# A change to a kernel

A Trainium2 kernel in raw Bass. Each change is traced through the code before it is run; then its result is given, and at the end why.

## The inputs

From the reference program:

~~~python
kernel_name = 'mk_lm_tower_d1_tok_ids256_r4_4aa2df'
~~~

The reference program's inputs, by name, type and shape:

~~~text
x: int32 [128, 128]
L0_tok_spans0: int32 [1024, 4]
L0_tok_spans1: int32 [1024, 4]
L0_tok_spans2: int32 [1024, 4]
L0_tok_emb_table: float32 [8000, 192]
L0_tok_w_down: float32 [192, 64]
L0_tok_b_down: float32 [64]
L0_tok_wc1: float32 [64, 256]
L0_tok_bc1: float32 [256]
L0_tok_wc2: float32 [256, 64]
L0_tok_bc2: float32 [64]
L0_attn_time_w: float32 [512]
L0_attn_time_mix_k: float32 [1, 1, 64]
L0_attn_time_mix_v: float32 [1, 1, 64]
L0_attn_time_mix_r: float32 [1, 1, 64]
L0_attn_Wk: float32 [64, 64]
L0_attn_Wv: float32 [64, 64]
L0_attn_Wr: float32 [64, 64]
L0_attn_Wo: float32 [64, 64]
L0_ffn_Wq_pk: float32 [64, 512]
L0_ffn_pk_keys: float32 [2, 64, 8, 32]
L0_ffn_Wq: float32 [64, 512]
L0_ffn_keys_table: float32 [32768, 64]
L0_ffn_values_table: float32 [32768, 64]
L0_ffn_Wo: float32 [512, 64]
~~~

## The kernel

This version passes the check below. Parts that the changes do not touch are left out, as marked.

~~~python
from contextlib import ExitStack
import concourse.bass as bass
from concourse import mybir
import numpy as np
F32 = mybir.dt.float32
BF16 = mybir.dt.bfloat16
I32 = mybir.dt.int32
U32 = mybir.dt.uint32
U16 = mybir.dt.uint16
ALU = mybir.AluOpType
ACT = mybir.ActivationFunctionType
AX = mybir.AxisListType
P = 128
B, T, C = 128, 128, 64
N_TOK = B * T
VOCAB, D_EMB = 8000, 192
N_SPAN, SPAN, ROUNDS = 1024, 4, 3
PAD = -100.0
EPS = 1e-5
HEADS, KEYS, TOPK = 8, 64, 16
NUM_KV = KEYS * KEYS
D_KEY = 32
TIME_LEN = 512
NEG = -3.0e38
MASKED = -1.0e30
BLOCK = 4
BT = BLOCK * T
DENSE, PICKED = 6, 2
UNITS = (B // BLOCK) * DENSE
CI, CJ = 16, 8
NI, NJ = KEYS // CI, KEYS // CJ
CHUNKS = NI * NJ
SLOTS = 2 * CHUNKS
HALF = CHUNKS // 2
PER = CHUNKS * DENSE // BLOCK
PSN, LOOK, PDN, LAG = 2, 2, 2, 2
ED, WD = 4, 6
ATT_GROUPS = 4
ATT_SLOTS = (9, 22, 35, 48)
SIDE0_ROWS, SIDE1_ROWS = 4 * CI, 4 * CJ
ROWS = SIDE0_ROWS + SIDE1_ROWS
SIDE_ROWS = 4 * KEYS
LOAD_HALF = 16 * (NI + NJ // 2 + 1)
TABLES = 16 * (DENSE * 2 * NJ * NI + 2 * PICKED)
CODE = 32
GROUP = P // TOPK
TILES = T // GROUP
GATHERS = PICKED * TILES
LUMP = 16
GROUPS = GATHERS // LUMP
RELAY = PICKED * T
FOLDS = ((25, 25), (12, 13), (6, 7), (3, 4), (2, 2), (1, 1))
FOLD_SLOTS = (14, 15, 15, 16, 16, 16)
XOR_SLOTS = (2, 4, 6, 7, 8, 9, 19, 20, 23, 24, 27, 28)
PAIR_SLOTS = (10, 29, 30, 31, 32, 33)
TREE = 11
ROW_GROUPS = DENSE // 2
STAIR_STEPS = HEADS // 2 + 3
TOPK_STEPS = HEADS + 3
NEWTON = 3
def gather_slot(n):
    return (38, 48, 58, 68)[n // 8] + n % 8
def chunk_of(s):
    return None if s % 4 == 3 else 3 * (s // 4) + s % 4
RUNS = [TOPK // (a + 1) for a in range(TOPK)]
STARTS = [sum(RUNS[:a]) for a in range(TOPK)]
PAIRS = sum(RUNS)
def wait(eng, sem, value):
    if isinstance(value, int) and value <= 0:
        return
    eng.wait_ge(sem, value)
def tower(nc, x, spans0, spans1, spans2, emb_table, w_down, b_down, wc1, bc1, wc2, bc2,
          time_w, mix_k, mix_v, mix_r, Wk, Wv, Wr, Wo, Wq_pk, pk_keys, Wq, keys_table,
          values_table, Wo_ffn, out):
    ctx = ExitStack()
    with ctx:
        def sb(name, shape, dt):
            return ctx.enter_context(nc.sbuf_tensor(name, shape, dt))
        def pb(name):
            return ctx.enter_context(nc.psum_tensor(name, [P, 512], F32))
        def sem(name):
            return ctx.enter_context(nc.semaphore(name))
        def dram(name, shape, dt):
            return nc.dram_tensor(name, shape, dt, kind="Internal").ap()
        buf_d = dram("buf_d", (N_TOK, C), F32)
        tgt_d = dram("tgt_d", (ROUNDS, N_SPAN), F32)
        tw_d = dram("tw_d", (2, T), F32)
        tab_d = dram("tab_d", (DENSE, P, CHUNKS, P), F32)
        pick_d = [dram(f"pick_d{g}", (NUM_KV, P), F32) for g in range(PICKED)]
        rows_d = dram("rows_d", (UNITS, 2 * SIDE_ROWS, BT), BF16)
        kv_d = dram("kv_d", (B // BLOCK * HEADS, P, BT), F32)
        h1_d = dram("h1_d", (B, T, C), F32)
        xn_d = dram("xn_d", (B, C, T), F32)
        scratch_s = sb("scratch_s", [P, 2 * CHUNKS * BT // 2], F32)
        table_s = sb("table_s", [P, CHUNKS * P], F32)
        hot_s = sb("hot_s", [P, 2 * DENSE * KEYS * TOPK // 2], F32)
        parts_s = sb("parts_s", [P, DENSE * 2 * SIDE_ROWS // 2], F32)
        rowsT_s = sb("rowsT_s", [P, 4 * DENSE * P // 2], F32)
        combo = scratch_s[:, 0:8192].bitcast(BF16).rearrange("p (c t) -> p c t", c=CHUNKS)
        picks = scratch_s[:, 8192:8192 + GATHERS * P].rearrange("p (g n d) -> p g n d", g=PICKED, n=TILES)
        table = table_s[:, :].rearrange("p (c d) -> p c d", c=CHUNKS)
        hot = hot_s[:, :].bitcast(U16).rearrange("p (s h i a) -> p s h i a", s=2, h=DENSE, i=KEYS)
        parts = parts_s[:, :].bitcast(BF16)
        parts0 = parts.rearrange("p (h s r) -> p h s r", h=DENSE, s=2)[:, :, 0, :].rearrange(
            "p h (g q i) -> p h g q i", g=NI, q=4)
        parts1 = parts.rearrange("p (h s r) -> p h s r", h=DENSE, s=2)[:, :, 1, :].rearrange(
            "p h (g q i) -> p h g q i", g=NJ, q=4)
        rowsT = rowsT_s[:, :].bitcast(BF16)
        emb_t = scratch_s[:, 0:4 * 4 * D_EMB].rearrange("p (k j d) -> p k j d", k=4, j=4)
        meanT = scratch_s[:, 3072:3072 + 1024]
        eT1 = scratch_s[:, 4096:4096 + 4 * P]
        eT2 = scratch_s[:, 5120:5120 + 4 * P]
        same = scratch_s[:, 6144:6144 + 1024]
        junk = scratch_s[:, 7168:7168 + 1024]
        src_t = scratch_s[:, 8192:8192 + 2048].rearrange("p (g s d) -> p g s d", g=8, s=SPAN)
        mean_t = scratch_s[:, 10240:10240 + 512].rearrange("p (g d) -> p g d", g=8)
        hidT = scratch_s[:, 11776:11776 + 2048].rearrange("p (m n) -> p m n", m=2)
        comp_t = scratch_s[:, 13824:13824 + 512].rearrange("p (g d) -> p g d", g=8)
        tgt_row = hot_s[:, 0:ROUNDS * N_SPAN].rearrange("p (r n) -> p r n", r=ROUNDS)
        later = hot_s[:, 3072:3072 + 1024]
        id_f = sb("id_f", [P, P], F32)
        id_b = sb("id_b", [P, P], BF16)
        flip = scratch_s[:, 14336:14336 + P]
        triT = sb("triT", [P, P], F32)
        toepT = sb("toepT", [P, P], F32)
        toep_raw = scratch_s[:, 14464:14464 + P]
        toep_mid = scratch_s[:, 14592:14592 + P]
        causal = sb("causal", [P, P], F32)
        sel_s = sb("sel_s", [ROWS, P], BF16)
# ... lines 130 to 133 left out
        pick_t = sb("pick_t", [P, GROUP], F32)
        pick_n = sb("pick_n", [P, TILES], F32)
        pick_p = sb("pick_p", [P, GROUP], F32)
        fence_t = sb("fence_t", [P, 4], F32)
# ... lines 138 to 169 left out
        E = sb("E", [P, ED, BT], F32)
        W = sb("W", [P, WD, BT], F32)
# ... lines 172 to 176 left out
        rstd = sb("rstd", [P, 1], F32)
        vareps = sb("vareps", [P, 1], F32)
        lnv = sb("lnv", [P, 1], F32)
        guess = sb("guess", [P, 1], F32)
        newt = sb("newt", [P, 2], F32)
        xn2 = sb("xn2", [P, 2, C], F32)
        xxT = sb("xxT", [P, T], F32)
        k_e = sb("k_e", [P, C], F32)
        k_c = sb("k_c", [P, C], F32)
        kv_t = sb("kv_t", [P, C], F32)
        e_r = sb("e_r", [P, C], F32)
        den = sb("den", [P, C], F32)
        rden = sb("rden", [P, C], F32)
        rwkv = sb("rwkv", [P, C], F32)
        rwT = sb("rwT", [C, T], F32)
        h1 = sb("h1", [P, C], F32)
        xn = sb("xn", [P, C], F32)
        xnT = sb("xnT", [C, T], F32)
        sim = sb("sim", [P, 2, HEADS, KEYS], F32)
        simr = sb("simr", [P, 2, HEADS, KEYS], F32)
        top = sb("top", [P, 2, HEADS, TOPK], F32)
        idx = sb("idx", [P, 2, HEADS, TOPK], U16)
        code = sb("code", [P, 2, DENSE, TOPK], U16)
        idx1_up = sb("idx1_up", [P, PICKED, TOPK], U16)
        pair_key = sb("pair_key", [P, PICKED, PAIRS], U16)
        pair_rep = sb("pair_rep", [P, PICKED, PAIRS, TOPK], U16)
        pair_hot = sb("pair_hot", [P, PICKED, PAIRS, TOPK], U16)
        place = sb("place", [P, PICKED, TOPK], U16)
        cand = sb("cand", [P, HEADS, PAIRS], F32)
        candr = sb("candr", [P, HEADS, PAIRS], F32)
        picked = cand[:, 0:DENSE]
        best = sb("best", [P, HEADS, TOPK], F32)
        ebest = sb("ebest", [P, HEADS, TOPK], F32)
        zsum = sb("zsum", [P, HEADS], F32)
        rz = sb("rz", [P, PICKED], F32)
        lnz0 = sb("lnz0", [P, DENSE], F32)
        zinv = sb("zinv", [P, DENSE], F32)
        zrel = sb("zrel", [P, DENSE], F32)
        lnz = sb("lnz", [P, DENSE], F32)
        shift0 = sb("shift0", [P, DENSE], F32)
        count = sb("count", [P, DENSE, TOPK], F32)
        resid = sb("resid", [P, 2, DENSE, KEYS], F32)
        vals = sb("vals", [P, 2, PICKED, TOPK], F32)
        spread = sb("spread", [P, 2 * PICKED, GROUP, TOPK], F32)
        gidx = sb("gidx", [P, 2, GATHERS], U32)
        gweight = sb("gweight", [P, 2, GATHERS, GROUP], F32)
        kv_c = sb("kv_c", [P, HEADS, T], F32)
        xnT_c = sb("xnT_c", [C, T], F32)
        h1_c = sb("h1_c", [P, C], F32)
        qT = sb("qT", [C, HEADS, T], F32)
        att = sb("att", [P, 2, T], F32)
        attT = sb("attT", [P, HEADS, T], F32)
        vo = sb("vo", [P, HEADS, C], F32)
        nmax = sb("nmax", [P, 2], F32)
        asum = sb("asum", [P, 2], F32)
        rsum = sb("rsum", [P, 2], F32)
        res = sb("res", [P, C], F32)
        banks = [pb(f"ps_{n}") for n in range(PSN + PDN)]
        PS, PD = banks[:PSN], banks[PSN:]
        PO = pb("ps_o")
        XA = pb("ps_a")
        XC = pb("ps_c")
        GO = pb("ps_g")
        PG, PH = [PS[0], GO], PD
        XO = PO
        XAb = XA[:, :].bitcast(BF16)
        names = """loads_w loads_p loads_q loads_x loads_sp emb_in0 emb_in1 emb_in2 emb_in3 emb_tr
        emb_c1 emb_c2 emb_mm emb_out consts ids_ok sp_ok span_ok tw_w tw_in tgt_w
        tgt_in dup_ok buf_w src_in0 src_in1 masked summed mean_ok mean_tr mean_c hid_mm hid_ok comp_mm
        comp_ok scat_ok prep_step pk_tr pk_c pk_step pk_ok mix_ok toep_tr toep_c toep_mm toep_ok pick_c
        tab_w combo_in0 combo_in1 scores_ready test_ready exp_ready weights_ready pv_done kv_ready kv_w
        h0_in norm_step ve_ok lnv_ok guess_ok newton rstd_ok xn2_ok xn2_tr xxT_ok kvr_mm kclip_ok
        er_ok k_ok kv_ok scan_mm den_step rwkv_ok rw_tr rwT_ok proj_mm h1_ok xn_ok xn_tr xnT_ok h1_w xn_w
        sim_mm sim_ok topk_step up_ok cand_ok pair_ok rep_ok stair_step gap_ok
        count_step eexp_ok code_step z_ok rz_ok weight_ok lnz0_ok zinv_ok shift_step
        shifted_ok high_ok resid_ok mid_ok low_ok hot_ok tree_step
        pair_eq pair_mul fold_step spread_ok relay_mm gidx_ok gweight_ok order_ok gmm gkv_ok gkv_w
        rows_tr rows_c rows_w c_in q_mm q_ok
        att_mm vo_mm vo_ok masked_ok nmax_ok aexp_ok rsum_ok att_ok att_tr attT_ok o_mm res_ok out_w
        fence_v""".split()
        names += [f"pick{g}_in{hf}" for g in range(PICKED) for hf in range(2)]
        S = {n: sem(n) for n in names}
        block = ctx.enter_context(nc.Block())
        sp_src = [s.rearrange("(p g) s -> p g s", g=8) for s in (spans0, spans1, spans2)]
        keys_v = keys_table[0:DENSE * NUM_KV].rearrange("(h g j i2 i) d -> h j i g i2 d", h=DENSE, g=NJ, j=CJ, i2=NI)
        vals_v = values_table[0:DENSE * NUM_KV].rearrange("(h g j i2 i) d -> h j i g i2 d", h=DENSE, g=NJ, j=CJ, i2=NI)
        @block.sync
        def _(sp):
            sp.dma_start(ids_i, x).then_inc(S["loads_x"], 16)
            for r in range(ROUNDS):
                sp.dma_start(sp_i[:, r], sp_src[r]).then_inc(S["loads_sp"], 16)
            sp.dma_start(wd1, w_down[0:P, :]).then_inc(S["loads_w"], 16)
            sp.dma_start(wd2[0:C], w_down[P:D_EMB, :]).then_inc(S["loads_w"], 16)
            sp.dma_start(wd2[C:C + 1], b_down[None, :]).then_inc(S["loads_w"], 16)
            sp.dma_start(wc1_t[0:C], wc1).then_inc(S["loads_p"], 16)
            sp.dma_start(wc1_t[C:C + 1], bc1[None, :]).then_inc(S["loads_p"], 16)
            sp.dma_start(wc2_t, wc2.rearrange("(m k) n -> k m n", m=2)).then_inc(S["loads_p"], 16)
            sp.dma_start(bc2_t[0:1], bc2[None, :]).then_inc(S["loads_p"], 16)
            for lo in (0, C):
                for n, w in enumerate((Wk, Wv, Wr)):
                    sp.dma_start(w_mix[lo:lo + C, n * C:(n + 1) * C], w).then_inc(S["loads_q"], 16)
                for n, m in enumerate((mix_k, mix_v, mix_r)):
                    with nc.allow_non_contiguous_dma(reason="64 channel weights, once"):
                        sp.dma_start(mixes[lo:lo + C, n:n + 1], m.rearrange("a b c -> (a b) c").rearrange(
                            "a c -> c a")).then_inc(S["loads_q"], 16)
            sp.dma_start(wo_a[:, :], Wo).then_inc(S["loads_q"], 16)
            sp.dma_start(wq_t[:, :], Wq).then_inc(S["loads_q"], 16)
            sp.dma_start(wo_f[C:P], Wo_ffn.rearrange("(h d) n -> d h n", h=HEADS)).then_inc(S["loads_q"], 16)
            sp.dma_start(pkq[0:C], Wq_pk).then_inc(S["loads_q"], 16)
            for p_ in range(2):
                sp.dma_start(keys_t[0:C, p_ * 256:(p_ + 1) * 256],
                             pk_keys[p_].rearrange("k h d -> k (h d)")).then_inc(S["loads_q"], 16)
            sp.dma_start(tw_d[0:1, :], time_w[None, TIME_LEN - T:]).then_inc(S["tw_w"], 16)
            sp.wait_ge(S["consts"], 17)
            sp.dma_start(tw_d[1:2, :], junk[0:1, 0:T]).then_inc(S["tw_w"], 16)
            sp.wait_ge(S["tw_w"], 32)
            tw_rows = bass.AP(tensor=tw_d.tensor, offset=0, ap=[[1, P], [1, P]])
            sp.dma_start(toep_raw, tw_rows).then_inc(S["tw_in"], 16)
            sp.wait_ge(S["sp_ok"], 1)
            for r in range(ROUNDS):
                sp.dma_start(tgt_d[r].rearrange("(p g) -> p g", g=8), tg_f[:, r]).then_inc(S["tgt_w"], 16)
            sp.wait_ge(S["tgt_w"], 16 * ROUNDS)
            for r in range(ROUNDS):
                sp.dma_start(tgt_row[:, r], tgt_d[r:r + 1, :].to_broadcast([P, N_SPAN])).then_inc(
                    S["tgt_in"], 16)
            def order_tables(lo, hi):
                with sp.Fori(lo, hi) as h:
                    for kv, tab in enumerate((keys_v, vals_v)):
                        for j in range(CJ):
                            for i2 in range(NI):
                                sp.dma_start(
                                    tab_d[h, j * CI:(j + 1) * CI].rearrange(
                                        "i (g i2) d -> i g i2 d", i2=NI)[:, :, i2, kv * C:(kv + 1) * C],
                                    tab[h, j, :, :, i2, :]).then_inc(S["tab_w"], 16)
            for hf in range(2):
                sp.wait_ge(S["emb_out"], (P // 8) * (hf + 1))
                sp.dma_start(buf_d.rearrange("(p j) d -> p (j d)", p=P)[:, hf * 4096:(hf + 1) * 4096],
                             rowbufs[hf]).then_inc(S["buf_w"], 16)
            for g in range(PICKED):
                for kv, tab in enumerate((keys_table, values_table)):
                    sp.dma_start(pick_d[g][:, kv * C:(kv + 1) * C],
                                 tab[(DENSE + g) * NUM_KV:(DENSE + g + 1) * NUM_KV, :]).then_inc(S["tab_w"], 16)
            order_tables(0, DENSE)
            def snap(value):
                return value if isinstance(value, int) else sp.snap(value)
            def load_half(u, head, k, done, rows):
                wait(sp, S["pv_done"], done)
                sp.dma_start(table[:, k * HALF:(k + 1) * HALF], tab_d[head, :, k * HALF:(k + 1) * HALF, :]).then_inc(
                    S[f"combo_in{k}"], 16)
                if k == 0:
                    sp.wait_ge(S["rows_w"], rows)
                for g in range(NI):
                    src = rows_d[u, g * SIDE0_ROWS:(g + 1) * SIDE0_ROWS, :]
                    dst = combo[0:SIDE0_ROWS].rearrange("p (gj gi) t -> p gj gi t", gi=NI)[
                        :, k * (NJ // 2):(k + 1) * (NJ // 2), g, :]
                    sp.dma_start(dst, src[:, None, :].to_broadcast([SIDE0_ROWS, NJ // 2, BT])).then_inc(
                        S[f"combo_in{k}"], 16)
                for g in range(k * (NJ // 2), (k + 1) * (NJ // 2)):
                    src = rows_d[u, SIDE_ROWS + g * SIDE1_ROWS:SIDE_ROWS + (g + 1) * SIDE1_ROWS, :]
                    sp.dma_start(combo[SIDE0_ROWS:ROWS, g * NI:(g + 1) * NI, :],
                                 src[:, None, :].to_broadcast([SIDE1_ROWS, NI, BT])).then_inc(
                        S[f"combo_in{k}"], 16)
            def store_unit(m, x):
                if isinstance(m, int):
                    at = 4 * m - m % 2 + x
                else:
                    at = sp.snap(4 * m - m % 2 + x)
                sp.wait_ge(S["kv_ready"], 3 * m + x + 1)
                sp.dma_start(kv_d[bass.ds(at, 1)].rearrange("a p t -> (a p) t"), kv_out[:, :]).then_inc(S["kv_w"], 16)
            def load_next(q, par, m, w, rows):
                x, k = (3 * par + 1 + q) // 2, (par + 1 + q) % 2
                pair, x = (m + 1, 0) if x == 3 else (m, x)
                load_half(snap(3 * pair + x), snap(pair % 2 * 3 + x), k, PER * w + HALF * q, rows)
            def window(t, par, m, F, Tl, Gp, Bb, Ld, Cc, first=False, opening=False, last=False):
# ... lines 351 to 364 left out
                if F:
                    sp.wait_ge(S["h1_ok"], b + 1)
                    nb = snap((b + 1) % B)
                    sp.dma_start(h0[:, :], buf_d[bass.ds(nb * T, T), :]).then_inc(S["h0_in"], 16)
                    sp.dma_start(h1_d[bass.ds(b, 1)].rearrange("a t c -> (a t) c"), h1[:, :]).then_inc(S["h1_w"], 16)
                if Bb and par == 1:
# ... lines 371 to 388 left out
                if Ld:
                    at, full = snap(t - 8), snap(16 * (t - 7))
                    if Cc:
                        groups = snap(ATT_GROUPS * (t - 8))
                        sp.wait_ge(S["att_mm"], groups)
                    for stored in ("h1_w", "xn_w", "gkv_w"):
                        sp.wait_ge(S[stored], full)
                    sp.dma_start(xnT_c[:, :], xn_d[bass.ds(at, 1)].rearrange("a c t -> (a c) t")).then_inc(S["c_in"], 16)
                    sp.wait_ge(S["kv_w"], 48 * m if Bb else 16 * UNITS)
                    sp.dma_start(kv_c[:, :, :], kv_d[bass.ds((tb - 2) * HEADS, HEADS), :, bass.ds(tq * T, T)].rearrange(
# ... lines 399 to 402 left out
                if Ld:
                    sp.dma_start(h1_c[:, :], h1_d[bass.ds(at, 1)].rearrange("a t c -> (a t) c")).then_inc(S["c_in"], 16)
                if last:
                    store_unit(m, 2)
# ... lines 407 to 414 left out
        @block.gpsimd
        def _(pool):
            g = nc.gpsimd
            cs = S["consts"]
            g.memset(id_f[:, :], 0.0).then_inc(cs, 1)
            g.memset(id_b[:, :], 0.0).then_inc(cs, 1)
            g.memset(flip, 0.0).then_inc(cs, 1)
            g.memset(triT[:, :], 1.0).then_inc(cs, 1)
            g.memset(causal[:, :], 0.0).then_inc(cs, 1)
            g.memset(sel_s[:, :], 0.0).then_inc(cs, 1)
            g.memset(sel_d[:, :], 0.0).then_inc(cs, 1)
            g.memset(order_p[:, :], 0.0).then_inc(cs, 1)
            g.memset(junk[:, 0:T], 0.0).then_inc(cs, 1)
            g.memset(ones_r, 1.0).then_inc(cs, 1)
            g.memset(xxT[:, :], 0.0).then_inc(cs, 1)
            for n, m in enumerate((eT2[C:C + 1], meanT[C:C + 1])):
                pool.wait_ge(cs, 11 + n)
                g.memset(m, 1.0).then_inc(cs, 1)
            pool.wait_ge(cs, 13)
            g.iota(key_code[:, :, :], [[CODE, KEYS], [0, TOPK]], base=0, channel_multiplier=0,
                   allow_small_or_imprecise_dtypes=True).then_inc(cs, 1)
            g.iota(pair_no[:, :, :], [[1, PAIRS], [0, TOPK]], base=0, channel_multiplier=0,
                   allow_small_or_imprecise_dtypes=True).then_inc(cs, 1)
            g.iota(rank_no[:, :], [[1, TOPK]], base=0, channel_multiplier=0,
                   allow_small_or_imprecise_dtypes=True).then_inc(cs, 1)
            g.iota(later, [[1, N_SPAN]], base=0, channel_multiplier=-8,
                   allow_small_or_imprecise_dtypes=True).then_inc(cs, 1)
            pool.wait_ge(cs, 17)
            for m, base, step, op, fill in ((id_f[:, :], 0, -1, ALU.not_equal, 1.0),
                                            (id_b[:, :], 0, -1, ALU.not_equal, 1.0),
                                            (flip, -(P - 1), 1, ALU.not_equal, 1.0)):
                g.affine_select(out=m, in_=m, pattern=[[step, P]], compare_op=op, fill=fill, base=base,
                                channel_multiplier=1).then_inc(cs, 1)
            g.affine_select(out=triT[:, :], in_=triT[:, :], pattern=[[1, P]], compare_op=ALU.is_ge,
                            fill=0.0, base=0, channel_multiplier=-1).then_inc(cs, 1)
            g.affine_select(out=causal[:, :], in_=causal[:, :], pattern=[[-1, P]], compare_op=ALU.is_ge,
                            fill=MASKED, base=0, channel_multiplier=1).then_inc(cs, 1)
            n = 22
            for m, s0, s1 in ((sel_s, (0, CI, 2 * CI), (SIDE0_ROWS, SIDE0_ROWS + CJ, SIDE0_ROWS + 2 * CJ)),
                              (sel_d, (3 * CI,), (SIDE0_ROWS + 3 * CJ,))):
                v = m[:, :].rearrange("r (j i) -> r j i", i=CI)
                for base, pat in [(s, [[0, CJ], [-1, CI]]) for s in s0] + [(s, [[-1, CJ], [0, CI]]) for s in s1]:
                    pool.wait_ge(cs, n)
                    g.affine_select(out=v, in_=v, pattern=pat, compare_op=ALU.not_equal, fill=1.0,
                                    base=-base, channel_multiplier=1).then_inc(cs, 1)
                    n += 1
            pool.wait_ge(S["ids_ok"], 1)
            for n in range(P // 4):
                wait(pool, S["emb_tr"], n - 3)
                for j in range(4):
                    g.indirect_dma_start(emb_t[:, n % 4, j, :], None, emb_table,
                                         bass.IndirectOffsetOnAxis(ids_u[:, 4 * n + j:4 * n + j + 1], 0)).then_inc(
                        S[f"emb_in{n % 4}"], 16)
            pool.wait_ge(S["buf_w"], 32)
            pool.wait_ge(S["span_ok"], 1)
            for r in range(ROUNDS):
                if r:
                    pool.wait_ge(S["scat_ok"], 128 * r)
                    pool.wait_ge(S["summed"], 4 * r)
                for m in range(8):
                    for s in range(SPAN):
                        g.indirect_dma_start(src_t[:, m, s, :], None, buf_d,
                                             bass.IndirectOffsetOnAxis(sp_u[:, r, m, s:s + 1], 0)).then_inc(
                            S[f"src_in{m // 4}"], 16)
                pool.wait_ge(S["dup_ok"], 1)
                for hf in range(2):
                    pool.wait_ge(S[f"src_in{hf}"], 16 * 16 * (r + 1))
                for m in range(8):
                    if m % 4 == 0:
                        pool.wait_ge(S["comp_ok"], 2 * r + m // 4 + 1)
                    g.indirect_dma_start(buf_d, bass.IndirectOffsetOnAxis(tg_u[:, r, m:m + 1], 0),
                                         comp_t[:, m, :], None, bounds_check=N_TOK - 1,
                                         oob_is_err=False).then_inc(S["scat_ok"], 16)
            pool.wait_ge(S["tab_w"], TABLES)
            def window(t, par, m, F, Tl, Gp, Bb, Ld, Cc, first=False, opening=False, last=False):
                if not Tl:
                    return
                pool.wait_ge(S["gidx_ok"], t + 1)
                for q in range(GROUPS):
                    h, first = q // (GROUPS // PICKED), q % (GROUPS // PICKED) * LUMP
                    if q:
                        hb, nb = (q * LUMP - 1) // TILES, (q * LUMP - 1) % TILES
                        pool.wait_ge(S[f"pick{hb}_in{nb // 8}"], 128 * t + 16 * (nb % 8 + 1))
                    wait(pool, S["order_ok"], GROUPS * (t - 1) + q + 1)
                    if first == 0:
                        wait(pool, S["gmm"], PICKED * (t - 1) + h + 1)
                    g.tensor_tensor(order_p[:, q:q + 1], order_p[:, GROUPS:], order_p[:, GROUPS:], ALU.add).then_inc(
                        S["order_ok"], 1)
                    for n in range(first, first + LUMP):
                        at = h * TILES + n
                        g.indirect_dma_start(picks[:, h, n, :], None, pick_d[h],
                                             bass.IndirectOffsetOnAxis(gidx[:, par, at:at + 1], 0)).then_inc(
                            S[f"pick{h}_in{n // 8}"], 16)
            run_windows(pool, window)
        @block.tensor
        def _(pe):
            mm, tr = nc.tensor.matmul, nc.tensor.transpose
            def fence(column):
                mm(column, id_b[:, :], id_b[:, 0:1], start=True, stop=True)
            pe.wait_ge(S["consts"], 30)
            pe.wait_ge(S["loads_w"], 48)
            pe.wait_ge(S["loads_q"], 18 * 16)
            for k in range(4):
                tr(PG[0][:, k * C:(k + 1) * C], pkq[0:C, k * P:(k + 1) * P], id_f[0:C, 0:C])
                last = tr(PG[1][:, k * C:(k + 1) * C], keys_t[0:C, k * P:(k + 1) * P], id_f[0:C, 0:C])
            last.then_inc(S["pk_tr"], 1)
            pe.wait_ge(S["pk_c"], 2)
            for n in range(2 * HEADS):
                wait(pe, S["pk_step"], n)
                k, r = n // 4, (n % 4) * D_KEY
                last = mm(PD[n // HEADS][0:C, (n % HEADS) * KEYS:(n % HEADS + 1) * KEYS],
                          pkqT[r:r + D_KEY, k, :], keysT[r:r + D_KEY, k, :], start=True, stop=True)
                last.then_inc(S["pk_step"], 1)
            pe.wait_ge(S["tw_in"], 16)
            tr(PO[:, 0:P], toep_raw, id_f[:, :]).then_inc(S["toep_tr"], 1)
            pe.wait_ge(S["toep_c"], 1)
            mm(PO[:, P:2 * P], toep_mid, flip, start=True, stop=True).then_inc(S["toep_mm"], 1)
            with pe.Fori(0, P // 16) as i:
                for k in range(4):
                    n = 4 * i + k
                    pe.wait_ge(S[f"emb_in{k}"], 64 * (i + 1))
                    for j in range(4):
                        tr(PS[0][:, j * P:(j + 1) * P], emb_t[:, k, j, 0:P], id_f[:, :])
                        last = tr(PD[0][0:C, j * P:(j + 1) * P], emb_t[:, k, j, P:D_EMB], id_f[:, :])
                    last.then_inc(S["emb_tr"], 1)
                    pe.wait_ge(S["emb_c1"], n + 1)
                    pe.wait_ge(S["emb_c2"], n + 1)
                    for j in range(4):
                        mm(XA[:, j * C:(j + 1) * C], eT1[:, j * P:(j + 1) * P], wd1, start=True, stop=False)
                        last = mm(XA[:, j * C:(j + 1) * C], eT2[0:C + 1, j * P:(j + 1) * P],
                                  wd2[0:C + 1], start=False, stop=True)
                    last.then_inc(S["emb_mm"], 1)
                    pe.wait_ge(S["emb_out"], n + 1)
            pe.wait_ge(S["loads_p"], 64)
            pe.wait_ge(S["pk_ok"], 2)
            pe.wait_ge(S["toep_ok"], 1)
            for n in range(2 * ROUNDS):
                hf, first = n % 2, 4 * (n % 2)
                pe.wait_ge(S["mean_ok"], n + 1)
                for m in range(4):
                    last = tr((XA, XC)[hf][0:C, m * P:(m + 1) * P], mean_t[:, first + m, :], id_f[:, :])
                last.then_inc(S["mean_tr"], 1)
                pe.wait_ge(S["mean_c"], n + 1)
                for m in range(2):
                    mm((PG, PH)[m][hf][:, :], wc1_t[0:C + 1, m * P:(m + 1) * P],
                       meanT[0:C + 1, hf * 512:(hf + 1) * 512], start=True, stop=True).then_inc(S["hid_mm"], 1)
                pe.wait_ge(S["hid_ok"], 2 * (n + 1))
                wait(pe, S["comp_ok"], n)
                for m in range(first, first + 4):
                    o = XO[:, m * C:(m + 1) * C]
                    for k in range(2):
                        mm(o, hidT[:, k, m * P:(m + 1) * P], wc2_t[:, k, :], start=k == 0, stop=False)
                    last = mm(o, ones_r[0:1, :], bc2_t[0:1, :], start=False, stop=True)
                last.then_inc(S["comp_mm"], 1)
            pe.wait_ge(S["comp_ok"], 2 * ROUNDS)
            pe.wait_ge(S["pick_c"], 3)
            def unit_of(j, par, m):
                return 3 * m + (3 * par + j // HALF) // 2
            def place_of(j, par):
                return (par + j // HALF) % 2 * HALF + j % HALF
            def chunk_scores(j, w, par, m):
                if j >= PER:
                    w, j, m, par = w + 1, j - PER, m + par, 1 - par
                c = place_of(j, par)
                if j % HALF == 0:
                    pe.wait_ge(S[f"combo_in{c // HALF}"], LOAD_HALF * (unit_of(j, par, m) + 1))
                wait(pe, S["exp_ready"], PER * w + j - PSN + 1)
                mm(PS[j % PSN][:, :], sel_s[:, :], combo[0:ROWS, c, :], start=True, stop=True).then_inc(
                    S["scores_ready"], 1)
            def chunk_test(j, w, par):
                wait(pe, S["weights_ready"], PER * w + j - PDN + 1)
                mm(PD[j % PDN][:, :], sel_d[:, :], combo[0:ROWS, place_of(j, par), :], start=True, stop=True).then_inc(
                    S["test_ready"], 1)
            def chunk_sum(j, w, par, m):
                if j < 0:
                    w, j, m, par = w - 1, j + PER, m - (1 - par), 1 - par
                c = place_of(j, par)
                if c == 0:
                    wait(pe, S["kv_ready"], unit_of(j, par, m))
                pe.wait_ge(S["weights_ready"], PER * w + j + 1)
                mm(PO[:, :], table[:, c, :], W[:, j % WD, :], start=c == 0, stop=c == CHUNKS - 1).then_inc(
                    S["pv_done"], 1)
            def gathered(s, t, b, par):
                for n in range(GATHERS):
                    if gather_slot(n) != (s if t is b else s + SLOTS):
                        continue
                    h, at = n // TILES, n % TILES
                    if n == 0:
                        pe.wait_ge(S["gweight_ok"], b + 1)
                        wait(pe, S["gkv_ok"], b)
                    if at % 8 == 0:
                        pe.wait_ge(S[f"pick{h}_in{at // 8}"], 128 * (b + 1))
                        fence(GO[:, n * GROUP:n * GROUP + 1])
                    ins = mm(GO[:, n * GROUP:(n + 1) * GROUP], picks[:, h, at, :], gweight[:, par, n, :],
                             start=True, stop=True)
                    if at == TILES - 1:
                        ins.then_inc(S["gmm"], 1)
            def front(s, b):
                if s == 0:
                    pe.wait_ge(S["xn2_ok"], b + 1)
                    wait(pe, S["sim_ok"], 2 * b)
                    wait(pe, S["rows_c"], ROW_GROUPS * (b - 1))
                    fence(XA[:, 0:1])
                    tr(XA[:, 0:P], xn2[:, :, :].rearrange("p a c -> p (a c)"), id_f[:, :]).then_inc(S["xn2_tr"], 1)
                if s == 4:
                    pe.wait_ge(S["xxT_ok"], 2 * (b + 1))
                    mm(XA[:, 0:3 * C], xxT[:, :], w_mix[:, :], start=True, stop=True).then_inc(S["kvr_mm"], 1)
                if s == 11:
                    pe.wait_ge(S["k_ok"], b + 1)
                    pe.wait_ge(S["kv_ok"], b + 1)
                    mm(XA[:, 192:256], triT[:, :], k_e[:, :], start=True, stop=True)
                    mm(XA[:, 256:320], toepT[:, :], kv_t[:, :], start=True, stop=True).then_inc(S["scan_mm"], 1)
                if s == 17:
                    pe.wait_ge(S["rwkv_ok"], b + 1)
                    fence(XA[:, 320:321])
                    tr(XA[0:C, 320:448], rwkv[:, :], id_f[:, :]).then_inc(S["rw_tr"], 1)
                if s == 21:
                    pe.wait_ge(S["rwT_ok"], b + 1)
                    fence(XA[:, 448:449])
                    mm(XA[:, 448:512], rwT[:, :], wo_a[:, :], start=True, stop=True).then_inc(S["proj_mm"], 1)
                if s == 32:
                    pe.wait_ge(S["xn_ok"], b + 1)
                    fence(XA[:, 0:1])
                    tr(XA[0:C, 0:P], xn[:, :], id_f[:, :]).then_inc(S["xn_tr"], 1)
                if s == 34:
                    pe.wait_ge(S["xnT_ok"], b + 1)
                    fence(XA[:, 0:1])
                    mm(XA[:, :], xnT[:, :], pk_m[:, 0:512], start=True, stop=True).then_inc(S["sim_mm"], 1)
                if s == 36:
                    pe.wait_ge(S["sim_ok"], 2 * b + 1)
                    fence(XA[:, 0:1])
                    mm(XA[:, :], xnT[:, :], pk_m[:, 512:1024], start=True, stop=True).then_inc(S["sim_mm"], 1)
            def tail(s, t, F):
                if s == 19:
                    pe.wait_ge(S["spread_ok"], t + 1)
                    wait(pe, S["gkv_ok"], t)
                    fence(GO[:, RELAY:RELAY + 1])
                    for q in range(2 * PICKED):
                        last = mm(GO[:, RELAY + q * TILES:RELAY + (q + 1) * TILES],
                                  spread[:, q].rearrange("p a k -> p (a k)"), pick_n[:, :], start=True, stop=True)
                    last.then_inc(S["relay_mm"], 1)
                if s in (40, 42, 44):
                    n = (s - 40) // 2
                    if n == 0:
                        pe.wait_ge(S["tree_step"], TREE * (t + 1))
                        pe.wait_ge(S["low_ok"], 2 * (t + 1))
                        if F:
                            pe.wait_ge(S["sim_ok"], 2 * t + 4)
                    else:
                        pe.wait_ge(S["rows_c"], ROW_GROUPS * t + n)
                    fence(XA[:, 0:1])
                    for j in range(8):
                        m = 8 * n + j
                        last = tr(XAb[:, j * P:(j + 1) * P], parts[:, m * P:(m + 1) * P], id_b[:, :])
                    last.then_inc(S["rows_tr"], 1)
            def attend(s, c):
                for q, at in ((0, 1), (1, 5)):
                    if s == at:
                        if q == 0:
                            pe.wait_ge(S["c_in"], 48 * (c + 1))
                            wait(pe, S["res_ok"], c)
                        else:
                            pe.wait_ge(S["q_ok"], 2 * c + 1)
                        fence(XC[:, 0:1])
                        for h in range(4):
                            last = mm(XC[0:C, h * T:(h + 1) * T], wq_t[:, (4 * q + h) * C:(4 * q + h + 1) * C],
                                      xnT_c[:, :], start=True, stop=True)
                        last.then_inc(S["q_mm"], 1)
                for hg, base in enumerate(ATT_SLOTS):
                    n = ATT_GROUPS * c + hg
                    if s == base - 1:
                        if hg == 0:
# ... lines 687 to 744 left out
        def _(act):
# ... lines 746 to 755 left out
            a(toepT[:, :], PO[:, P:2 * P], ACT.Copy).then_inc(S["toep_ok"], 1)
            for hf in range(2):
                with act.Fori(0, P // 32) as i:
                    for k in range(4):
                        n = 4 * i + k
                        act.wait_ge(S["emb_tr"], n + P // 8 * hf + 1)
                        a(eT1, PS[0][:, :], ACT.Copy).then_inc(S["emb_c1"], 1)
                        act.wait_ge(S["emb_mm"], n + P // 8 * hf + 1)
                        a(rowbufs[hf][:, bass.ds(n * 4 * C, 4 * C)], XA[:, 0:4 * C], ACT.Copy).then_inc(
                            S["emb_out"], 1)
            for n in range(2 * ROUNDS):
                hf = n % 2
                act.wait_ge(S["mean_tr"], n + 1)
                a(meanT[0:C, hf * 512:(hf + 1) * 512], (XA, XC)[hf][0:C, :], ACT.Copy).then_inc(S["mean_c"], 1)
                for m in range(2):
                    act.wait_ge(S["hid_mm"], 2 * n + m + 1)
                    a(hidT[:, m, hf * 512:(hf + 1) * 512], (PG, PH)[m][hf][:, :], ACT.Gelu_apprx_tanh).then_inc(
                        S["hid_ok"], 1)
            nc.scalar.preload_act_table_set("natural_log_exp_and_others")
            def chunk_exp(j, w):
                if j >= PER:
                    w, j = w + 1, j - PER
                act.wait_ge(S["scores_ready"], PER * w + j + 1)
                wait(act, S["weights_ready"], PER * w + j - ED + 1)
                a(E[:, j % ED, :], PS[j % PSN][:, :], ACT.Exp).then_inc(S["exp_ready"], 1)
            def unit_out(u):
                act.wait_ge(S["pv_done"], CHUNKS * (u + 1))
                wait(act, S["kv_w"], 16 * u)
                a(kv_out[:, :], PO[:, :], ACT.Copy).then_inc(S["kv_ready"], 1)
            def gather_out(t):
                act.wait_ge(S["gmm"], PICKED * t)
                wait(act, S["gkv_w"], 16 * (t - 1))
                a(kv_g[:, :, :], GO[:, 0:RELAY].rearrange("p (h t) -> p h t", h=PICKED), ACT.Copy).then_inc(S["gkv_ok"], 1)
            def root(n):
                a(lnv[:, :], vareps[:, :], ACT.Ln).then_inc(S["lnv_ok"], 1)
                act.wait_ge(S["lnv_ok"], n + 1)
                a(guess[:, :], lnv[:, :], ACT.Exp, scale=-0.5).then_inc(S["guess_ok"], 1)
            def early(s, b):
                if s == 58:
                    act.wait_ge(S["ve_ok"], 2 * b + 1)
                    root(2 * b)
            def front(s, b):
# ... lines 798 to 811 left out
                if s == 33:
                    act.wait_ge(S["xn_tr"], b + 1)
                    wait(act, S["xn_w"], 16 * b)
                    a(xnT[:, :], XA[0:C, 0:P], ACT.Copy).then_inc(S["xnT_ok"], 1)
                for side, at in ((0, 35), (1, 37)):
                    if s == at:
                        act.wait_ge(S["sim_mm"], 2 * b + side + 1)
                        wait(act, S["shifted_ok"], 2 * b)
# ... lines 820 to 851 left out
            def attend(s, c):
                for q, at in ((0, 3), (1, 7)):
                    if s == at:
                        act.wait_ge(S["q_mm"], 2 * c + q + 1)
                        a(qT[:, 4 * q:4 * q + 4, :], XC[0:C, :].rearrange("p (h t) -> p h t", h=4), ACT.Copy).then_inc(
# ... lines 857 to 909 left out
        def _(dve):
# ... lines 911 to 913 left out
            def fence(chain):
                v.tensor_copy(fence_t[:, chain:chain + 1], fence_t[:, 3:4])
            prep_n = [0]
            def step(ins):
                prep_n[0] += 1
                ins.then_inc(S["prep_step"], 1)
                dve.wait_ge(S["prep_step"], prep_n[0])
            def from_end(f, n, size):
                step(v.tensor_scalar(n, f, 0.0, float(size), ALU.is_lt, ALU.mult))
                step(v.tensor_tensor(f, f, n, ALU.add))
# ... lines 924 to 945 left out
            dve.wait_ge(S["consts"], 30)
            grid = id_f[:, :].rearrange("p (n a) -> p n a", n=TILES)
            v.tensor_reduce(pick_t[:, :], grid.rearrange("p n a -> p a n"), AX.X, ALU.add).then_inc(S["pick_c"], 1)
            v.tensor_reduce(pick_n[:, :], grid, AX.X, ALU.add).then_inc(S["pick_c"], 1)
# ... lines 950 to 969 left out
            for n in range(2 * ROUNDS):
                r, hf = n // 2, n % 2
                g = slice(4 * hf, 4 * hf + 4)
                src, mean = src_t[:, g], mean_t[:, g]
                dve.wait_ge(S[f"src_in{hf}"], 16 * 16 * (r + 1))
                v.tensor_tensor(src, src, sp_m[:, r, g, :, None].to_broadcast([P, 4, SPAN, C]),
                                ALU.mult).then_inc(S["masked"], 1)
# ... lines 977 to 984 left out
                wait(dve, S["scat_ok"], 128 * r)
                v.tensor_copy(comp_t[:, g], XO[:, hf * 256:(hf + 1) * 256].rearrange(
                    "p (g d) -> p g d", g=4)).then_inc(S["comp_ok"], 1)
            dve.wait_ge(S["pick_c"], 3)
            def chunk_mask(j, w):
                dve.wait_ge(S["exp_ready"], PER * w + j + 1)
                dve.wait_ge(S["test_ready"], PER * w + j + 1)
                wait(dve, S["pv_done"], PER * w + j - WD + 1)
                v.scalar_tensor_tensor(W[:, j % WD, :], PD[j % PDN][:, :], float(TOPK), E[:, j % ED, :],
                                       op0=ALU.is_lt, op1=ALU.mult).then_inc(S["weights_ready"], 1)
            def newton(k, n):
                if k == 0:
                    dve.wait_ge(S["guess_ok"], n + 1)
                    v.tensor_scalar(newt[:, 0:1], vareps[:, :], guess[:, :], guess[:, :], ALU.mult,
                                    ALU.mult).then_inc(S["newton"], 1)
                if k == 1:
                    dve.wait_ge(S["newton"], 2 * n + 1)
                    v.tensor_scalar(newt[:, 1:2], newt[:, 0:1], -0.5, 1.5, ALU.mult, ALU.add).then_inc(
                        S["newton"], 1)
                if k == 2:
                    dve.wait_ge(S["newton"], 2 * n + 2)
                    v.tensor_scalar(rstd[:, :], newt[:, 1:2], guess[:, :], None, ALU.mult).then_inc(S["rstd_ok"], 1)
# ... lines 1007 to 1155 left out
            def tail(s, t, par):
# ... lines 1157 to 1190 left out
                if s == 14:
                    dve.wait_ge(S["rz_ok"], t + 1)
                    v.tensor_tensor(vals[:, 1], ebest[:, DENSE:HEADS], rz[:, :, None].to_broadcast(
                        [P, PICKED, TOPK]), ALU.mult).then_inc(S["weight_ok"], 1)
                for at, (n, off) in enumerate(FOLDS):
                    if s != FOLD_SLOTS[at]:
                        continue
                    if at == 0:
                        dve.wait_ge(S["pair_mul"], t + 1)
                    else:
                        dve.wait_ge(S["fold_step"], len(FOLDS) * t + at)
                    to = pair_hot[:, :, 0:n] if at < len(FOLDS) - 1 else vals[:, 0, :, None, :]
                    v.tensor_tensor(to, pair_hot[:, :, 0:n], pair_hot[:, :, off:off + n], ALU.add).then_inc(
                        S["fold_step"], 1)
# ... lines 1205 to 1320 left out
def run_windows(eng, window):
    window(-1, 1, -3, True, False, False, False, False, False)
    window(0, 0, -2, True, True, False, False, False, False)
    for t in (1, 2):
        window(t, t % 2, (t - 4) // 2, True, True, True, False, False, False)
    window(3, 1, -1, True, True, True, False, False, False, first=True)
    window(4, 0, 0, True, True, True, True, False, False, opening=True)
    for t in (5, 6, 7):
        window(t, t % 2, (t - 4) // 2, True, True, True, True, False, False)
    window(8, 0, 2, True, True, True, True, True, False)
    with eng.Fori(4, B // 2 - 1) as i:
        window(2 * i + 1, 1, i - 2, True, True, True, True, True, True)
        window(2 * i + 2, 0, i - 1, True, True, True, True, True, True)
    window(B - 1, 1, B // 2 - 3, False, True, True, True, True, True)
    window(B, 0, B // 2 - 2, False, False, True, True, True, True)
    window(B + 1, 1, B // 2 - 2, False, False, False, True, True, True)
    window(B + 2, 0, B // 2 - 1, False, False, False, True, True, True)
    window(B + 3, 1, B // 2 - 1, False, False, False, True, True, True, last=True)
    with eng.Fori(B + 4, B + 8) as t:
        window(t, 0, 0, False, False, False, False, True, True)
    window(B + 8, 0, 0, False, False, False, False, False, True)
_INS = ["x", "L0_tok_spans0", "L0_tok_spans1", "L0_tok_spans2", "L0_tok_emb_table", "L0_tok_w_down",
# ... lines 1343 to 1346 left out
def kernel(**inputs):
    import concourse.bacc as bacc
    from concourse.bass_utils import run_bass_kernel_spmd
    arrays = {f"in_{n}": np.ascontiguousarray(inputs[n]) for n in _INS}
    nc = bacc.Bacc("TRN2", target_bir_lowering=False, num_devices=1)
    args = [nc.dram_tensor(f"in_{n}", arrays[f"in_{n}"].shape, mybir.dt.from_np(arrays[f"in_{n}"].dtype),
                           kind="ExternalInput").ap() for n in _INS]
    out = nc.dram_tensor("out_h", (B, T, C), F32, kind="ExternalOutput").ap()
    tower(nc, *args, out)
    r = run_bass_kernel_spmd(nc, [arrays], core_ids=[0])
    return r.results[0]["out_h"]
~~~

## The check

Each version is built for the chip and then run in the instruction-level simulator with its race detector on. The run must end, and the outputs must be finite and agree with the reference within bounds. A version can fail by a data race, a semaphore race, a deadlock, NaN or inf, wrong values, a read of memory that it has not written, or a refusal by the build. The simulator fills memory that was never written with NaN and refuses most reads of bytes that still belong to an earlier tile. The race detector takes semaphore waits and drains, with what follows from them, as order. Queue order serves between TensorE's matmuls and transposes, except in the row-tile case below; on another engine it does not order a compute instruction's write after an earlier compute instruction's read, whatever the distance. It also counts as data races, when nothing orders them, two engines on one PSUM bank and 32-partition quadrant, reads included; two matmuls from different row tiles of one tiling mode into one bank and quadrant; and two Pool instructions in which different Q7 cores both read or both write the same 16 partitions, the cores being counted from each operand's start partition. A wait on an engine's compute instruction covers its earlier compute instructions. Most reads of SBUF or PSUM bytes last written under another tensor's name are refused, padding included.

## Change 1, to the kernel above

~~~diff
--- before.py
+++ after.py
@@ -46,7 +46,7 @@
 GROUP = P // TOPK
 TILES = T // GROUP
 GATHERS = PICKED * TILES
-LUMP = 16
+LUMP = 4
 GROUPS = GATHERS // LUMP
 RELAY = PICKED * T
 FOLDS = ((25, 25), (12, 13), (6, 7), (3, 4), (2, 2), (1, 1))
@@ -492,8 +492,8 @@
                 pool.wait_ge(S["gidx_ok"], t + 1)
                 for q in range(GROUPS):
                     h, first = q // (GROUPS // PICKED), q % (GROUPS // PICKED) * LUMP
-                    if q:
-                        hb, nb = (q * LUMP - 1) // TILES, (q * LUMP - 1) % TILES
+                    if q > 1:
+                        hb, nb = ((q - 1) * LUMP - 1) // TILES, ((q - 1) * LUMP - 1) % TILES
                         pool.wait_ge(S[f"pick{hb}_in{nb // 8}"], 128 * t + 16 * (nb % 8 + 1))
                     wait(pool, S["order_ok"], GROUPS * (t - 1) + q + 1)
                     if first == 0:
~~~

### Trace

1. Hunk 1: `LUMP` goes from 16 to 4. With `TILES = 128 // 8 = 16` and `GATHERS = 32`, `GROUPS` goes from 2 to 8. It touches `order_p` columns, `order_ok` counts and the split of the pool gather loop. Hunk 2: the wait on `pick{h}_in{..}` starts at `q > 1` rather than `q >= 1`, and names the last gather of the group two back rather than the group just issued.

2. Indices of the loop. `h, first = q // (GROUPS // PICKED), q % (GROUPS // PICKED) * LUMP` gives `h = q // 4`, `first = (q % 4) * 4`. q=0 covers h0 n 0..3; q=3 covers n 12..15; q=4 covers h1 n 0..3; q=7 covers h1 n 12..15. All 32 gathers are issued once, and `at` runs 0..31. `first == 0` holds at q=0 and q=4, so the `gmm` wait still precedes each half's first overwrite of `picks`. Coverage is intact.

3. Does `order_p` have room? The code writes `order_p[:, q:q + 1]` for q 0..7 and reads `order_p[:, GROUPS:]`, that is from column 8. The allocation is in a left-out part; the printed names fit a width tied to `GROUPS`, but this cannot be settled. The memset covers `order_p[:, :]` and the pool waits on `consts` afterwards, so the read columns would be written.

4. `order_ok` counts: each window adds 8. The wait is `GROUPS * (t - 1) + q + 1`. At t=0 it is at most 0 and is skipped; at t=1, q=0 it is 1, and 8 are already issued; at t=1, q=7 it is 8. It asks for the earlier write of the same column, which earlier program text supplies, so it neither hangs nor leaves the write to column q unordered.

5. PE consumption: `pe.wait_ge(S[f"pick{h}_in{at // 8}"], 128 * (b + 1))` asks for all eight gathers of 16 each. It is a full count, and the next window's gathers on that semaphore come only after `gmm`. These waits remain sound.

6. Now the pool waits, window t=0. At q=0 gathers 0..3 are issued on `pick0_in0`. At q=1 there is no wait on a pick semaphore, so gathers 4..7 are issued on the same `pick0_in0`, because `n // 8` is 0 for both groups. At q=2, `(q - 1) * LUMP - 1 = 3`, so hb=0, nb=3 and the wait is `pick0_in0 >= 64`. Can increments other than those of gathers 0..3 meet it? Eight gathers are then possibly in flight, able to bring 128. Nothing makes the pool see gathers 0..3 complete before 4..7 are issued.

7. Does issuing on one Pool queue order the completions? The Trainium skill's DMA page says that each transfer's 16 engines finish independently, that nothing orders DMAs across engines, and that when two in flight share one semaphore, a wait for the earlier one's total can pass on the later one's early completions. So value 64 can be made of, say, parts of gather 3's and gather 4's increments. The wait does not identify which transfers finished.

8. How did the earlier version avoid this? With 16 per group, its only such wait was at q=1 with nb=15: `pick0_in1 >= 128t + 128`, the full count of all eight issued on that semaphore. No other gather on it was outstanding beyond those eight.

9. The other new waits. q=3: nb=7, `pick0_in0 >= 128`, full, with 8..11 on `pick0_in1`; sound. q=4: 11 gives `pick0_in1 >= 64` after gathers 8..15 were issued; same ambiguity. q=5: nb=15, full. q=6: 19 gives hb=1, nb=3, `pick1_in0 >= 64` with eight issued; ambiguous. q=7: full at `pick1_in0 >= 128`. A middle window t=50 repeats it with base 6400: q=2 asks for 6464 while up to 6528 may arrive. The last Tl window, t=127, has base 16256 and the same form.

10. Would the ambiguity damage data or hang? The data readers wait on full counts (step 5), the waits are all reachable since at least the needed gathers are already issued, and fewer gathers are outstanding than before. So neither wrong values nor a deadlock follows; the fault is the partial wait itself.

11. Weighing: the waits at q=2, 4 and 6 can be met by different sets of increments, and this holds on every schedule from the first Tl window on. The check counts such a wait as a semaphore race whether or not data depends on it. The unseen width of `order_p` is a smaller risk, for a build refusal. The forecast is a semaphore race on `pick0_in0` at window 0, q=2.

Verdict before the run: it fails with a semaphore race (chance of passing: 6 in 100).

### Result

The version failed with a semaphore race.

~~~text
SemaphoreRace: Pool (I-2490) waits for semaphore $240 pick0_in0 >= 64, which can be met by Pool (I-2466) (incremented it to 16), Pool (I-2469) (incremented it to 32), Pool (I-2472) (incremented it to 48), Pool (I-2475) (incremented it to 64) and also by Pool (I-2479) (incremented it to 80), Pool (I-2482) (incremented it to 96), Pool (I-2485) (incremented it to 112), Pool (I-2488) (incremented it to 128): on hardware the wait may pass after either.
~~~

## Trying a fix

Step 9, with steps 6 and 7, found it. At q=2 Pool waits for `pick0_in0 >= 64`: gathers 0..3 give the 16 to 64 increments, and gathers 4..7, already issued on it, the 80 to 128. The waits at q=4 and q=6 repeat the slip.

~~~diff
--- before.py
+++ after.py
@@ -494,6 +494,6 @@
                     h, first = q // (GROUPS // PICKED), q % (GROUPS // PICKED) * LUMP
                     if q > 1:
-                        hb, nb = ((q - 1) * LUMP - 1) // TILES, ((q - 1) * LUMP - 1) % TILES
-                        pool.wait_ge(S[f"pick{hb}_in{nb // 8}"], 128 * t + 16 * (nb % 8 + 1))
+                        hb, nb = (q - 2) // (GROUPS // PICKED), (q - 2) % (GROUPS // PICKED)
+                        pool.wait_ge(S[f"pick{hb}_in{nb % 2}"], 128 * t + 16 * LUMP * (nb // 2 + 1))
                     wait(pool, S["order_ok"], GROUPS * (t - 1) + q + 1)
                     if first == 0:
@@ -505,5 +505,5 @@
                         g.indirect_dma_start(picks[:, h, n, :], None, pick_d[h],
                                              bass.IndirectOffsetOnAxis(gidx[:, par, at:at + 1], 0)).then_inc(
-                            S[f"pick{h}_in{n // 8}"], 16)
+                            S[f"pick{h}_in{n // LUMP % 2}"], 16)
             run_windows(pool, window)
         @block.tensor
@@ -603,6 +603,6 @@
                         pe.wait_ge(S["gweight_ok"], b + 1)
                         wait(pe, S["gkv_ok"], b)
-                    if at % 8 == 0:
-                        pe.wait_ge(S[f"pick{h}_in{at // 8}"], 128 * (b + 1))
+                    if at in (0, LUMP):
+                        pe.wait_ge(S[f"pick{h}_in{at // LUMP}"], 128 * (b + 1))
                         fence(GO[:, n * GROUP:n * GROUP + 1])
                     ins = mm(GO[:, n * GROUP:(n + 1) * GROUP], picks[:, h, at, :], gweight[:, par, n, :],
~~~

Adjacent groups now alternate semaphores, so each Pool wait counts everything issued on its semaphore; the group still in flight uses another. Each semaphore still gains 128 per window. `PE` takes both full counts, at gathers 0 and 4, before it reads what they cover, and `gmm` still holds back the next window's increments. A left-out user of the old split, or the unseen width of `order_p`, is the remaining risk, and a small one. Chance of passing: 90 in 100.

The patched version passed the check.

The run confirms that alternating the semaphores between adjacent groups removes the race; the patched version was not run on a chip. It is a cure: `LUMP = 4` and two groups in flight stay, and every Pool wait counts all that was issued on its semaphore. It gives up some overlap: the matmul of gather 0 now waits for 8..11 too. The three hunks were tested only together.

## Why change 1 failed

The message shows which rule decides the case: an increment that a wait does not count must be ordered after the wait, or after the increments that the wait counts. The Trainium skill's DMA page supports it, since a DMA's engines finish independently. Before the change the full count at q=1 protected these lines.

On a chip the ambiguity is real, but likely harmless here (not run). The matmuls waited for the full `128 * (b + 1)`, reuse of `picks` waits on `gmm`, and the early wait only paces issue, with at most 12 of a window's gathers unfinished where the passing kernel allowed 16.

The trace in hindsight. The forecast was right, by the right cause. Steps 6 and 7 decided it, and both hold. The width of `order_p` in step 3 rested on a left-out line. The result settles that the build accepts it, since the simulator reached the pick wait, and the patched version keeps eight groups. The later partial waits at q=4 and q=6 are not shown by the failing run, which stopped at the first; they follow from the same arithmetic.

To carry over. When a change splits a DMA batch into smaller groups and lets a second group be issued before the first is awaited, check that each wait asks for the full count of everything issued so far on its semaphore, except what was issued only after the increments that the wait counts had been awaited. Otherwise give groups that are in flight together different semaphores and move every waiter to the new names and counts.
